# A change to a kernel

A Trainium2 kernel in Tile for eight cores. Each change is traced through the code before it is run; then its result is given, and at the end why.

## The inputs

From the reference program:

~~~python
kernel_name = 'mk_adaln_d1_jaxref_r8_1c12f7'
~~~

The reference program's inputs, by name, type and shape, before any split over the cores:

~~~text
L0_attn_hidden_states: bfloat16 [4, 512, 256]
L0_attn_Wq: bfloat16 [2048, 256]
L0_attn_bq: bfloat16 [2048]
L0_attn_Wk: bfloat16 [2048, 256]
L0_attn_bk: bfloat16 [2048]
L0_attn_Wv: bfloat16 [2048, 256]
L0_attn_bv: bfloat16 [2048]
L0_attn_Wo: bfloat16 [256, 2048]
L0_attn_bo: bfloat16 [256]
L0_ffn_W_fc: bfloat16 [1024, 256]
L0_ffn_W_proj: bfloat16 [256, 1024]
L0_c: bfloat16 [4, 256]
L0_wmod: bfloat16 [256, 1536]
~~~

## The kernel

This version passes the check below. Lines that stand in the diff are not repeated here, as marked.

~~~python
import numpy as np
import ml_dtypes
from concourse import mybir
import concourse.bass as bass
from concourse.libnrt import (
    PhysicalAddress,
    get_dma_mask_from_physical,
    logical_to_physical_core_id,
)
from concourse.masks import make_identity
F = mybir.dt.float32
B = mybir.dt.bfloat16
A = mybir.AluOpType
AF = mybir.ActivationFunctionType
X = mybir.AxisListType.X
# ... lines 16 to 22 stand in the diff
    return {
        "L0_attn_hidden_states": (bat, None, None),
        "L0_c": (bat, None),
        "L0_attn_Wq": ("hbm", None),
        "L0_attn_Wk": ("hbm", None),
        "L0_attn_Wv": ("hbm", None),
        "L0_attn_bq": ("hbm",),
        "L0_attn_bk": ("hbm",),
        "L0_attn_bv": ("hbm",),
        "L0_attn_Wo": (None, "hbm"),
        "L0_ffn_W_fc": (all8, None),
        "L0_ffn_W_proj": (None, all8),
    }
def _tables():
    d = np.arange(0, 128, 2, dtype=np.float32)
    inv = (1.0 / (np.float32(10000.0) ** (d / np.float32(128)))).astype(np.float32)
    fr = inv[:, None] * np.arange(512, dtype=np.float32)[None, :]
    cs = np.stack([np.cos(fr), np.sin(fr)], 1)
    cs = np.concatenate([cs, cs], 0).astype(ml_dtypes.bfloat16)
    sel = np.zeros((2, 128, 2), np.float32)
    sel[0, :, 0] = 1.0
    sel[1, :, 1] = 1.0
    return cs, sel
def kernel(tc, ins, outs):
    nc = tc.nc
    V, S, G, T = nc.vector, nc.scalar, nc.gpsimd, nc.tensor
    cs_np, sel_np = _tables()
    cs_d = nc.inline_tensor(cs_np, name="rope_tab")
    sel_d = nc.inline_tensor(sel_np, name="half_sel")
    x_d = ins["L0_attn_hidden_states"]
    Wq, Wk, Wv, Wo = (ins["L0_attn_W" + n] for n in "qkvo")
    bq, bk, bv, bo = (ins["L0_attn_b" + n] for n in "qkvo")
    Wfc, Wpj = ins["L0_ffn_W_fc"], ins["L0_ffn_W_proj"]
    c_d, wm_d = ins["L0_c"], ins["L0_wmod"]
    with (
        tc.tile_pool(name="const", bufs=1) as cp,
        tc.tile_pool(name="work", bufs=2) as wp,
        tc.tile_pool(name="pss", bufs=2, space=PSUM) as pS,
        tc.tile_pool(name="psp", bufs=2, space=PSUM) as pP,
        tc.tile_pool(name="psc", bufs=1, space=PSUM) as pC,
# ... lines 63 to 80 stand in the diff
        wk = cp.tile([128, 8, 256], B, name="wk")
        wv = cp.tile([128, 8, 256], B, name="wv")
        wo = cp.tile([128, 2, 1024], B, name="wo")
        wq_r = Wq[:, :].rearrange("(h d) i -> d h i", d=128)
# ... lines 85 to 158 stand in the diff
                for two in range(2):
                    ps = pS.tile([128, 2, 512], F, name="pj", tag="sp")
# ... lines 161 to 175 stand in the diff
                for half in range(2):
                    for k in range(2):
# ... lines 178 to 205 stand in the diff
                nh = 2 * np_
                W = 512 // np_
                sp = pS.tile([128, nh, W], F, name="sp", tag="sp")
                for q in range(np_):
                    p = p0 + q
                    for two in range(2):
                        for hh in range(2):
                            b0 = 64 * hh
                            T.matmul(sp[:, hh * np_ + q, 0:w], qk[b0 : b0 + 64, p, two, 0, 128 * j : 128 * j + 128], qk[b0 : b0 + 64, p, two, 1, 0:w], start=(two == 0), stop=False)
                    for hh in range(2):
                        T.matmul(sp[:, hh * np_ + q, 128 * j : w], idt[:], msk[:], start=False, stop=True)
# ... lines 217 to 249 stand in the diff
                    for q in range(nq):
                        for hh in range(2):
# ... lines 252 to 294 stand in the diff
                for k in range(2):
                    T.transpose(hp[:, k], x2[:, 128 * k : 128 * k + 128], idt[:])
# ... lines 297 to 302 stand in the diff
                    for r in range(4 * half, 4 * half + 4):
                        for k in range(2):
                            T.matmul(up[:, r], every[:, r, 128 * k : 128 * k + 128], h2[:, k], start=(k == 0), stop=(k == 1))
# ... lines 306 to 311 stand in the diff
                    T.matmul(gp[:], hq[:, r], hq[:, r], start=(r == 0), stop=(r == 7))
                for r in range(8):
                    T.matmul(fo[:], hq[:, r], w2g[:, r], start=(r == 0), stop=(r == 7))
                jk = wp.tile([128, 128], F, name="jk", tag="jk")
                sq = wp.tile([128, 2], F, name="sq", tag="sq")
# ... lines 317 to 323 stand in the diff
                    b0 = arm.logical % 128 - r
                    phys = [logical_to_physical_core_id(b0 + q, arm.node_id_4, trn_type="TRN2") for q in range(8)]
                    t0 = PhysicalAddress.from_phys(phys[0])
                    if r:
                        cc.remote_dma(fin[:, ci, r], fin[:, ci, 0], remote_sem=s_f[ci], pid=t0.pnc, routing_id=t0.rid, dma_engine_mask=get_dma_mask_from_physical(pa.phys, t0.phys))
                    else:
                        n = sum(bin(get_dma_mask_from_physical(q, t0.phys)).count("1") for q in phys[1:])
                        cc.wait_inc(s_f[ci], n, acquire=[fin[:, ci]])
# ... lines 332 to 436 stand in the diff
~~~

## The check

Each version is built for the chip and then run in the instruction-level simulator with its race detector on. The run must end, and the outputs must be finite and agree with the reference within bounds. A version can fail by a data race, a semaphore race, a deadlock, NaN or inf, wrong values, a read of memory that it has not written, or a refusal by the build. The simulator fills memory that was never written with NaN and refuses most reads of bytes that still belong to an earlier tile. Tile gives a tile its slot at its first write; tiles of one tag take their slots in the order in which the code first writes them, while other ready work may be reordered; a deadlock over slots is found when the kernel is built.

## Change 1, to the kernel above

~~~diff
--- before.py
+++ after.py
@@ -16,7 +16,10 @@
 POOL = mybir.EngineType.Pool
 PSUM = bass.MemoryType.PSUM
 SC = 128.0 ** -0.5
-CHUNKS = [(2, 3), (0, 1)]
+CHUNKS = [(0, 1), (2, 3)]
+ACT = mybir.EngineType.Activation
+DVE = mybir.EngineType.DVE
+PE = mybir.EngineType.PE
 def input_shard_spec():
     all8 = ("core_a", "core_b", "hbm")
     bat = ("core_a", "core_b")
@@ -63,18 +66,8 @@
     ):
         x_sb = cp.tile([128, 4, 256], B, name="x_sb")
         x_r = x_d[0].rearrange("(c p) i -> p c i", p=128)
-        nc.sync.dma_start(out=x_sb[:, 0:2], in_=x_r[:, 0:2])
         cT = cp.tile([128, 2], B, name="cT")
-        nc.scalar.dma_start(out=cT[:], in_=c_d[0].rearrange("(k p) -> p k", p=128), allow_slow_non_contiguous=True)
-        nc.sync.dma_start(out=x_sb[:, 2:4], in_=x_r[:, 2:4])
         rows = cp.tile([24, 128], B, name="rows")
-        for r0, bb in ((0, bq), (8, bk)):
-            for two in range(2):
-                nc.gpsimd.dma_start(
-                    out=rows[r0 + 4 * two : r0 + 4 * two + 4, :].rearrange("p (h d) -> p h d", h=2),
-                    in_=bb[:].rearrange("(p h two d) -> two p h d", h=2, two=2, d=64)[two],
-                )
-        nc.gpsimd.dma_start(out=rows[16:24, :], in_=bv[:].rearrange("(h d) -> h d", d=128))
         wm = cp.tile([128, 2, 1536], B, name="wm")
         wm_r = wm_d[:, :].rearrange("(k p) j -> p k j", p=128)
         wq = cp.tile([128, 8, 256], B, name="wq")
@@ -85,74 +78,89 @@
         wk_r = Wk[:, :].rearrange("(h d) i -> d h i", d=128)
         wv_r = Wv[:, :].rearrange("(h d) i -> d h i", d=128)
         cs = cp.tile([128, 2, 512], B, name="cs")
+        wfc = cp.tile([128, 256], B, name="wfc")
+        wpj = cp.tile([128, 2, 128], B, name="wpj")
+        bo_b = cp.tile([128, 256], B, name="bo_b")
+        sel = cp.tile([128, 2], F, name="sel")
+        pid = nc.sync.partition_id()
+        nc.sync.dma_start(out=x_sb[:, 0:2], in_=x_r[:, 0:2])
+        nc.scalar.dma_start(out=cT[:], in_=c_d[0].rearrange("(k p) -> p k", p=128), allow_slow_non_contiguous=True)
+        nc.sync.dma_start(out=x_sb[:, 2:4], in_=x_r[:, 2:4])
+        nc.scalar.dma_start(out=wk[:, 0:4], in_=wk_r[:, 0:4])
         nc.sync.dma_start(out=wq[:, 0:4], in_=wq_r[:, 0:4])
-        nc.scalar.dma_start(out=wk[:, 0:4], in_=wk_r[:, 0:4])
+        for r0, bb in ((0, bq), (8, bk), (16, bv)):
+            nc.scalar.dma_start(out=rows[r0 : r0 + 8, :], in_=bb[:].rearrange("(h d) -> h d", d=128))
         nc.sync.dma_start(out=wm[:, :, 0:512], in_=wm_r[:, :, 0:512])
+        nc.sync.dma_start(out=wfc[:], in_=Wfc[:, :])
+        nc.sync.dma_start(out=wpj[:], in_=Wpj[:, :].rearrange("(k p) h -> p k h", p=128))
         nc.sync.dma_start(out=cs[:], in_=cs_d[:])
-        nc.sync.dma_start(out=wv[:], in_=wv_r)
         nc.sync.dma_start(out=wq[:, 4:8], in_=wq_r[:, 4:8])
         nc.sync.dma_start(out=wk[:, 4:8], in_=wk_r[:, 4:8])
-        wfc = cp.tile([128, 256], B, name="wfc")
-        wpj = cp.tile([128, 2, 128], B, name="wpj")
-        nc.sync.dma_start(out=wfc[:], in_=Wfc[:, :])
-        nc.sync.dma_start(out=wpj[:], in_=Wpj[:, :].rearrange("(k p) h -> p k h", p=128))
+        nc.sync.dma_start(out=sel[:], in_=sel_d[bass.ds(pid % 2, 1)].rearrange("o p s -> p (o s)"))
+        nc.sync.dma_start(out=wv[:], in_=wv_r)
         nc.sync.dma_start(out=wm[:, :, 512:1536], in_=wm_r[:, :, 512:1536])
+        nc.sync.dma_start(out=bo_b[:], in_=bo[:].rearrange("(o j) -> o j", o=1).to_broadcast([128, 256]))
         nc.sync.dma_start(out=wo[:], in_=Wo[:, :].rearrange("(k p) o -> p k o", p=128))
-        bo_b = cp.tile([128, 256], B, name="bo_b")
-        nc.sync.dma_start(out=bo_b[:], in_=bo[:].rearrange("(o j) -> o j", o=1).to_broadcast([128, 256]))
-        sel = cp.tile([128, 2], F, name="sel")
-        pid = nc.sync.partition_id()
-        nc.sync.dma_start(out=sel[:], in_=sel_d[bass.ds(pid % 2, 1)].rearrange("o p s -> p (o s)"))
-        hf = cp.tile([128, 4], F, name="hf")
-        G.memset(hf[:], -0.5)
-        idt = cp.tile([128, 128], B, name="idt")
-        make_identity(nc, idt[:])
-        msk = cp.tile([128, 128], B, name="msk")
-        G.memset(msk[:], 0.0)
-        G.affine_select(out=msk[:], in_=msk[:], pattern=[[-1, 128]], compare_op=A.is_ge, fill=-1.0e9, base=0, channel_multiplier=1)
-        one1 = cp.tile([1, 128], B, name="one1")
-        G.memset(one1[:], 1.0)
         every = cp.tile([128, 8, 512], B, name="every")
         recv = cp.tile([128, 2, 256], B, name="recv")
         fin = cp.tile([128, 2, 8, 256], B, name="fin")
-        with tc.collective(replica_groups=[list(range(8))], shared_outs=[every[:], recv[:], fin[:]], sems=5) as cc:
+        with (
+            tc.manual_schedule(engines={PE, ACT, DVE, POOL}),
+            tc.collective(replica_groups=[list(range(8))], shared_outs=[every[:], recv[:], fin[:]], sems=5) as cc,
+        ):
             s_w, s_x, s_f = cc.sems[0], cc.sems[1:3], cc.sems[3:5]
+            hf = cp.tile([128, 4], F, name="hf")
+            jnk = cp.tile([1, 2], F, name="jnk")
+            idt = cp.tile([128, 128], B, name="idt")
+            msk = cp.tile([128, 128], B, name="msk")
+            one1 = cp.tile([1, 128], B, name="one1")
+            G.memset(hf[:], -0.5)
+            make_identity(nc, idt[:])
+            V.memset(jnk[:], 1.0)
+            S.activation(jnk[:, 0:1], jnk[:, 1:2], AF.Exp)
+            V.memset(one1[:], 1.0)
             ce = cp.tile([128, 2], F, name="ce")
             sT = cp.tile([128, 2], B, name="sT")
-            S.activation(ce[:], cT[:], AF.Exp, scale=-1.0)
-            V.tensor_scalar(ce[:], ce[:], 1.0, None, A.add)
-            V.reciprocal(ce[:], ce[:])
-            V.tensor_tensor(sT[:], ce[:], cT[:], A.mult)
+            sTb = cp.tile([128, 2, 128], B, name="sTb")
             st = cp.tile([128, 4, 6], F, name="st")
             mv = cp.tile([128, 4, 2], F, name="mv")
             rs = cp.tile([128, 4], F, name="rs")
             ve = cp.tile([128, 4], F, name="ve")
             xn = cp.tile([128, 4, 256], B, name="xn")
+            S.activation(ce[:], cT[:], AF.Exp, scale=-1.0)
             for c in range(4):
                 V.bn_stats(st[:, c], x_sb[:, c])
             for c in range(4):
                 V.bn_aggr(mv[:, c], st[:, c])
             V.tensor_scalar(ve[:], mv[:, :, 1], 1e-5, None, A.add)
-            G.tensor_tensor(rs[:], ve[:], hf[:], A.pow)
+            S.activation(rs[:], ve[:], AF.Sqrt)
+            S.activation(jnk[:, 0:1], jnk[:, 1:2], AF.Exp)
+            V.tensor_scalar(ce[:], ce[:], 1.0, None, A.add)
+            V.reciprocal(ce[:], ce[:])
+            V.tensor_tensor(sT[:], ce[:], cT[:], A.mult)
+            V.reciprocal(rs[:], rs[:])
             for c in range(4):
                 V.tensor_scalar(xn[:, c], x_sb[:, c], mv[:, c, 0:1], rs[:, c : c + 1], A.subtract, A.mult)
+            G.memset(msk[:], 0.0)
+            G.affine_select(out=msk[:], in_=msk[:], pattern=[[-1, 128]], compare_op=A.is_ge, fill=-1.0e9, base=0, channel_multiplier=1)
+            G.memset(fin[:, :, 1:8].bitcast(F), 0.0)
             wT = cp.tile([128, 4, 2, 2, 2, 2, 64], B, name="wT")
             wvT = cp.tile([128, 2, 1024], B, name="wvT")
             woT = cp.tile([128, 8, 256], B, name="woT")
             def wqk_T(p):
-                for wi, w in enumerate((wq, wk)):
+                for wi, w in ((1, wk), (0, wq)):
                     tp = pP.tile([128, 2, 2, 2, 64], B, name="tp", tag="ptp")
                     for k in range(2):
                         for h in range(2):
                             T.transpose(tp[:, k, h].rearrange("p a b -> p (a b)"), w[:, 2 * p + h, 128 * k : 128 * k + 128], idt[:])
                     for k in range(2):
-                        (S.copy if wi else V.tensor_copy)(wT[:, p, wi, k].rearrange("p two h d -> p h two d"), tp[:, k])
+                        (S.copy if k else V.tensor_copy)(wT[:, p, wi, k].rearrange("p two h d -> p h two d"), tp[:, k])
             def wv_T(half):
                 tp = pP.tile([128, 2, 4, 128], B, name="tp", tag="ptp")
                 for k in range(2):
                     for h in range(4):
                         T.transpose(tp[:, k, h], wv[:, 4 * half + h, 128 * k : 128 * k + 128], idt[:])
-                (S.copy if half else V.tensor_copy)(wvT[:, :, 512 * half : 512 * half + 512], tp[:].rearrange("p k h d -> p k (h d)"))
+                V.tensor_copy(wvT[:, :, 512 * half : 512 * half + 512], tp[:].rearrange("p k h d -> p k (h d)"))
             qk = cp.tile([128, 4, 2, 2, 512], B, name="qk")
             def qkproj(p):
                 raw = wp.tile([128, 2, 2, 512], B, name="raw", tag="raw")
@@ -161,15 +169,15 @@
                     for wi in range(2):
                         for k in range(2):
                             T.matmul(ps[:, wi], wT[:, p, wi, k, two].rearrange("p h d -> p (h d)"), hT[:, k], start=(k == 0), stop=(k == 1))
-                    S.activation(raw[:, two, 0], ps[:, 0], AF.Identity, bias=bqs[:, 4 * two + p : 4 * two + p + 1], scale=SC)
-                    S.activation(raw[:, two, 1], ps[:, 1], AF.Identity, bias=rT[:, 8 + 4 * two + p : 9 + 4 * two + p])
+                    S.activation(raw[:, two, 0], ps[:, 0], AF.Identity, bias=bqs[:, two, p : p + 1], scale=SC)
+                    S.activation(raw[:, two, 1], ps[:, 1], AF.Identity, bias=bqk[:, two, 4 + p : 5 + p])
                 t1 = wp.tile([128, 2, 2, 512], B, name="t1", tag="t1")
                 t2 = wp.tile([128, 2, 2, 512], B, name="t2", tag="t2")
-                r4 = raw[:].rearrange("p a b t -> p (a b) t")
-                V.tensor_tensor(t1[:].rearrange("p a b t -> p (a b) t"), r4, cs[:, 0:1].to_broadcast([128, 4, 512]), A.mult)
-                V.tensor_tensor(t2[:].rearrange("p a b t -> p (a b) t"), r4, cs[:, 1:2].to_broadcast([128, 4, 512]), A.mult)
+                for two in range(2):
+                    V.tensor_tensor(t1[:, two], raw[:, two], cs[:, 0:1].to_broadcast([128, 2, 512]), A.mult)
+                    V.tensor_tensor(t2[:, two], raw[:, two], cs[:, 1:2].to_broadcast([128, 2, 512]), A.mult)
+                (G if p else V).tensor_tensor(qk[:, p, 1], t1[:, 1], t2[:, 0], A.add)
                 V.tensor_tensor(qk[:, p, 0], t1[:, 0], t2[:, 1], A.subtract)
-                V.tensor_tensor(qk[:, p, 1], t1[:, 1], t2[:, 0], A.add)
             v_sb = cp.tile([128, 4, 1024], B, name="v_sb")
             def vproj(c):
                 ps = pS.tile([128, 2, 512], F, name="pv", tag="sp")
@@ -178,28 +186,108 @@
                         T.matmul(ps[:, half], hT[:, k, 128 * c : 128 * c + 128], wvT[:, k, 512 * half : 512 * half + 512], start=(k == 0), stop=(k == 1))
                 S.copy(v_sb[:, c], ps[:].rearrange("p a b -> p (a b)"))
             wqk_T(0)
-            rt_ps = pP.tile([128, 1024], B, name="rt_ps", tag="ptp")
-            T.transpose(rt_ps[:, 0:24], rows[:], idt[0:24, 0:24])
-            rT = cp.tile([128, 24], F, name="rT")
-            V.tensor_copy(rT[:], rt_ps[:, 0:24])
-            bqs = cp.tile([128, 8], F, name="bqs")
-            V.tensor_scalar(bqs[:], rT[:, 0:8], SC, None, A.mult)
             m_ps = pC.tile([128, 256], F, name="m_ps", tag="cx")
-            for j in range(4):
-                for k in range(2):
-                    T.matmul(m_ps[:, j : j + 1], wm[:, k, 128 * j : 128 * j + 128], sT[:, k : k + 1], start=(k == 0), stop=(k == 1))
+            for two in range(2):
+                for hh in range(2):
+                    T.matmul(m_ps[64 * hh : 64 * hh + 64, 16 + 8 * two : 24 + 8 * two], rows[:, 64 * two : 64 * two + 64], idt[0:24, hh:16:2], start=True, stop=True)
+            T.matmul(m_ps[:, 32:40], rows[:], idt[0:24, 16:24], start=True, stop=True)
+            bqk = cp.tile([128, 2, 8], F, name="bqk")
+            bqs = cp.tile([128, 2, 8], F, name="bqs")
+            bvb = cp.tile([128, 8], B, name="bvb")
             m1 = cp.tile([128, 4], F, name="m1")
-            V.tensor_copy(m1[:, 0:2], m_ps[:, 0:2])
-            V.tensor_scalar(m1[:, 2:4], m_ps[:, 2:4], 1.0, None, A.add)
             hT = cp.tile([128, 2, 512], B, name="hT")
             h_ps = pP.tile([128, 2, 512], B, name="h_ps", tag="ptp")
             for c in range(4):
                 for k in range(2):
                     T.transpose(h_ps[:, k, 128 * c : 128 * c + 128], xn[:, c, 128 * k : 128 * k + 128], idt[:])
+            for j in range(4):
+                for k in range(2):
+                    T.matmul(m_ps[:, j : j + 1], wm[:, k, 128 * j : 128 * j + 128], sT[:, k : k + 1], start=(k == 0), stop=(k == 1))
+            V.tensor_copy(m1[:, 0:2], m_ps[:, 0:2])
+            V.tensor_scalar(m1[:, 2:4], m_ps[:, 2:4], 1.0, None, A.add)
             V.tensor_scalar(hT[:, 0], h_ps[:, 0], m1[:, 2:3], m1[:, 0:1], A.mult, A.add)
             S.activation(hT[:, 1], h_ps[:, 1], AF.Identity, bias=m1[:, 1:2], scale=m1[:, 3:4])
-            items = [(3, 0, 1), (3, 1, 1), (3, 2, 1), (3, 3, 1), (2, 0, 1), (2, 1, 1), (2, 2, 1), (2, 3, 1), (1, 0, 2), (1, 2, 2), (0, 0, 4)]
-            state = {}
+            mb = m_ps[:, 16:32].rearrange("p (a b) -> p a b", a=2)
+            V.tensor_copy(bqk[:], mb)
+            V.tensor_scalar(bqs[:], mb, SC, None, A.mult)
+            V.tensor_copy(bvb[:], m_ps[:, 32:40])
+            V.tensor_copy(sTb[:], sT[:, :, None].to_broadcast([128, 2, 128]))
+            tern = cp.tile([128, 2, 256], B, name="tern")
+            mine = cp.tile([128, 512], B, name="mine")
+            def ternary(n):
+                src = (wfc[:], wpj[:].rearrange("p k h -> p (k h)"))[n]
+                g4 = lambda t: t.rearrange("p (g e) -> p g e", g=4)
+                s4 = wp.tile([128, 4], F, name="s4", tag="s4")
+                sb = wp.tile([128, 4], B, name="sb4", tag="sb4")
+                th = wp.tile([128, 2, 4], F, name="th", tag="th")
+                pos = wp.tile([128, 256], B, name="pos", tag="pos")
+                neg = wp.tile([128, 256], B, name="neg", tag="neg")
+                V.tensor_reduce(s4[:], g4(src), X, A.add, apply_absolute_value=True)
+                V.tensor_scalar(sb[:], s4[:], 1.0 / 64.0, 1e-8, A.mult, A.max)
+                V.tensor_scalar(th[:, 0], sb[:], 0.501953125, None, A.mult)
+                V.tensor_scalar(th[:, 1], sb[:], -0.501953125, None, A.mult)
+                V.tensor_tensor(g4(pos[:]), g4(src), th[:, 0, :, None].to_broadcast([128, 4, 64]), A.is_gt)
+                V.tensor_tensor(g4(neg[:]), g4(src), th[:, 1, :, None].to_broadcast([128, 4, 64]), A.is_lt)
+                G.tensor_tensor(pos[:], pos[:], neg[:], A.subtract)
+                G.tensor_tensor(g4(tern[:, n]), g4(pos[:]), sb[:, :, None].to_broadcast([128, 4, 64]), A.mult)
+            def gather_w():
+                tt_ps = pP.tile([128, 4, 128], B, name="tt_ps", tag="ptp")
+                for k in range(2):
+                    T.transpose(tt_ps[:, k], tern[:, 0, 128 * k : 128 * k + 128], idt[:])
+                    T.transpose(tt_ps[:, 2 + k], tern[:, 1, 128 * k : 128 * k + 128], idt[:])
+                S.copy(mine[:], tt_ps[:].rearrange("p a b -> p (a b)"))
+                inc = cc.remote_dma_broadcast_einops(every[:], mine[:], remote_sem=s_w, repeat="R p f -> S p R f")
+                cc.wait_inc(s_w, inc, acquire=[every[:]])
+            gg = cp.tile([128, 2, 256], B, name="gg")
+            m2 = cp.tile([128, 4], F, name="m2")
+            gr = cp.tile([128, 512], F, name="gr")
+            gm = cp.tile([128, 512], F, name="gm")
+            be = cp.tile([1, 256], B, name="be")
+            def gates():
+                g_ps = pS.tile([128, 2, 512], F, name="g_ps", tag="sp")
+                for gi, j0 in ((0, 512), (1, 1280)):
+                    for k in range(2):
+                        T.matmul(g_ps[:, 0, 256 * gi : 256 * gi + 256], sTb[:, k], wm[:, k, j0 : j0 + 256], start=(k == 0), stop=(k == 1))
+                for j in range(4):
+                    for k in range(2):
+                        T.matmul(g_ps[:, 1, j : j + 1], wm[:, k, 768 + 128 * j : 768 + 128 * j + 128], sT[:, k : k + 1], start=(k == 0), stop=(k == 1))
+                S.activation(gr[:], g_ps[:, 0], AF.Copy, scale=-1.0)
+                V.tensor_copy(m2[:, 0:2], g_ps[:, 1, 0:2])
+                V.tensor_scalar(m2[:, 2:4], g_ps[:, 1, 2:4], 1.0, None, A.add)
+                V.scalar_tensor_tensor(gm[:], g_ps[:, 0], 0.25, gr[:], A.max, A.max)
+                V.tensor_scalar(gr[:], g_ps[:, 0], 0.0, 2.0, A.is_ge, A.mult)
+                V.scalar_tensor_tensor(gg[:].rearrange("p a b -> p (a b)"), gr[:], 1.0, gm[:], A.subtract, A.mult)
+            def wo_T(hh):
+                tp = pP.tile([128, 4, 256], B, name="tp", tag="ptp")
+                for h in range(4):
+                    for k in range(2):
+                        T.transpose(tp[:, h, 128 * k : 128 * k + 128], wo[:, k, 128 * (4 * hh + h) : 128 * (4 * hh + h) + 128], idt[:])
+                V.tensor_tensor(woT[:, 4 * hh : 4 * hh + 4], tp[:], gg[:, 0:1].to_broadcast([128, 4, 256]), A.mult)
+            def bias_row():
+                be_ps = pC.tile([128, 256], F, name="be_ps", tag="cx")
+                for h in range(8):
+                    T.matmul(be_ps[0:1, 0:256], bvb[:, h : h + 1], woT[:, h], start=(h == 0), stop=(h == 7))
+                V.tensor_copy(be[:], be_ps[0:1, 0:256])
+            bases = [cp.tile([128, 256], F, name=f"base{ci}") for ci in range(2)]
+            gbo = cp.tile([128, 256], F, name="gbo")
+            def base_x(ci):
+                ja, jb = CHUNKS[ci]
+                tmp = wp.tile([128, 256], F, name="tmp", tag="tmp")
+                G.tensor_tensor(bases[ci][:], x_sb[:, ja], sel[:, 0:1].to_broadcast([128, 256]), A.mult)
+                G.tensor_tensor(tmp[:], x_sb[:, jb], sel[:, 1:2].to_broadcast([128, 256]), A.mult)
+                G.tensor_tensor(bases[ci][:], bases[ci][:], tmp[:], A.add)
+            def base_bo():
+                G.tensor_tensor(gbo[:], gg[:, 0], bo_b[:], A.mult)
+                for ci in range(2):
+                    G.tensor_tensor(bases[ci][:], bases[ci][:], gbo[:], A.add)
+            w2g = cp.tile([128, 8, 256], B, name="w2g")
+            def w2g_half(h):
+                G.tensor_tensor(w2g[:, 4 * h : 4 * h + 4], every[:, 4 * h : 4 * h + 4, 256:512], gg[:, 1:2].to_broadcast([128, 4, 256]), A.mult)
+            items = [(1, 0, 2), (1, 2, 2), (0, 0, 4), (2, 0, 1), (2, 1, 1), (2, 2, 1), (2, 3, 1), (3, 0, 1), (3, 1, 1), (3, 2, 1), (3, 3, 1)]
+            N = len(items)
+            Ps, Ls, Pns, PTs = {}, {}, {}, {}
+            cts = {}
+            fs = {}
             def scores(i):
                 j, p0, np_ = items[i]
                 w = 128 * (j + 1)
@@ -217,33 +305,36 @@
                 nm = wp.tile([128, 8], F, name="nm", tag="nm", bufs=4)
                 V.tensor_reduce(nm[:, 0:nh], sp[:, :, 0:w], X, A.max, negate=True)
                 P = wp.tile([128, nh, W], B, name="P", tag="P", bufs=3)
-                Pn = wp.tile([128, nh, W], B, name="Pn", tag="Pn", bufs=3)
                 l = wp.tile([128, 8], F, name="l", tag="l", bufs=4)
                 for h in range(nh):
                     S.activation(P[:, h, 0:w], sp[:, h, 0:w], AF.Exp, bias=nm[:, h : h + 1], accum_out=l[:, h : h + 1])
+                Ps[i], Ls[i] = P, l
+            def norm(i, eng):
+                j, p0, np_ = items[i]
+                w, nh, W = 128 * (j + 1), 2 * np_, 512 // np_
+                P, l = Ps[i], Ls[i]
+                Pn = wp.tile([128, nh, W], B, name="Pn", tag="Pn", bufs=3)
                 V.reciprocal(l[:, 0:nh], l[:, 0:nh])
-                G.tensor_tensor(Pn[:, :, 0:w], P[:, :, 0:w], l[:, 0:nh, None].to_broadcast([128, nh, w]), A.mult)
-                state[i] = Pn
+                eng.tensor_tensor(Pn[:, :, 0:w], P[:, :, 0:w], l[:, 0:nh, None].to_broadcast([128, nh, w]), A.mult)
+                Pns[i] = Pn
             def transp(i):
                 j, p0, np_ = items[i]
                 nh, nb = 2 * np_, j + 1
-                Pn = state[i]
+                Pn = Pns[i]
                 tp = pP.tile([128, nh, 4 // np_, 128], B, name="ptp", tag="ptp")
                 for h in range(nh):
                     for b in range(nb):
                         T.transpose(tp[:, h, b], Pn[:, h, 128 * b : 128 * b + 128], idt[:])
                 PT = wp.tile([128, nh, 4 // np_, 128], B, name="PT", tag="PT", bufs=2)
                 V.tensor_copy(PT[:, :, 0:nb], tp[:, :, 0:nb])
-                state[i] = PT
+                PTs[i] = PT
             def context(i):
                 j, p0, np_ = items[i]
                 nb = j + 1
-                PT = state[i]
+                PT = PTs[i]
                 if p0 == 0:
-                    op = pC.tile([128, 256], F, name="op", tag="op")
-                    state["op", j] = op
-                    T.matmul(op[:], one1[:], be[:], start=True, stop=False)
-                op = state["op", j]
+                    cts[j] = wp.tile([128, 8, 128], B, name="ct", tag="ct")
+                ct = cts[j]
                 for q0 in range(0, np_, 2):
                     nq = min(2, np_)
                     cx = pC.tile([128, 2 * nq, 128], F, name="cx", tag="cx")
@@ -252,43 +343,50 @@
                             h = 2 * (p0 + q0 + q) + hh
                             for b in range(nb):
                                 T.matmul(cx[:, 2 * q + hh], v_sb[:, b, 128 * h : 128 * h + 128], PT[:, hh * np_ + q0 + q, b], start=(b == 0), stop=(b == nb - 1))
-                    cxs = wp.tile([128, 2 * nq, 128], B, name="cxs", tag="cxs", bufs=3)
-                    S.copy(cxs[:], cx[:])
-                    for q in range(2 * nq):
-                        h = 2 * (p0 + q0) + q
-                        T.matmul(op[:], cxs[:, q], woT[:, h], start=False, stop=(h == 7))
-                if p0 + np_ == 4:
-                    finish_tile(j)
-            def finish_tile(j):
-                ci = 0 if j >= 2 else 1
-                ja, jb = CHUNKS[ci]
-                op = state["op", j]
+                    S.copy(ct[:, 2 * (p0 + q0) : 2 * (p0 + q0) + 2 * nq], cx[:])
+            def out_proj(j):
+                ci = j // 2
+                ix = j - CHUNKS[ci][0]
+                ct = cts[j]
+                op = pC.tile([128, 256], F, name="op", tag="op")
+                T.matmul(op[:], one1[:], be[:], start=True, stop=False)
+                for h in range(8):
+                    T.matmul(op[:], ct[:, h], woT[:, h], start=False, stop=(h == 7))
+                own, oth = sel[:, ix : ix + 1], sel[:, 1 - ix : 2 - ix]
                 base = bases[ci]
-                if j == jb:
+                if ("snd0", ci) not in fs:
                     snd0 = wp.tile([128, 256], F, name="snd0", tag="snd0")
-                    state["snd0", ci] = snd0
-                    V.tensor_scalar(snd0[:], op[:], sel[:, 0:1], None, A.mult)
-                    V.scalar_tensor_tensor(base[:], op[:], sel[:, 1:2], base[:], A.mult, A.add)
+                    fs["snd0", ci] = snd0
+                    V.tensor_scalar(snd0[:], op[:], oth, None, A.mult)
+                    V.scalar_tensor_tensor(base[:], op[:], own, base[:], A.mult, A.add)
                     return
                 snd = wp.tile([128, 256], B, name="snd", tag="snd")
-                V.scalar_tensor_tensor(snd[:], op[:], sel[:, 1:2], state["snd0", ci][:], A.mult, A.add)
+                V.scalar_tensor_tensor(snd[:], op[:], oth, fs["snd0", ci][:], A.mult, A.add)
                 for arm in tc.SwitchCoreId([POOL], n=128):
                     pa = arm.pa
                     cc.remote_dma(recv[:, ci], snd[:], remote_sem=s_x[ci], pid=pa.pnc ^ 1, routing_id=pa.rid, dma_engine_mask=get_dma_mask_from_physical(pa.phys, pa.phys ^ 1))
                 cc.wait_inc(s_x[ci], 16, acquire=[recv[:, ci]])
-                V.scalar_tensor_tensor(base[:], op[:], sel[:, 0:1], base[:], A.mult, A.add)
+                V.scalar_tensor_tensor(base[:], op[:], own, base[:], A.mult, A.add)
+            def rstd(dst, src, last):
+                if last:
+                    S.activation(dst, src, AF.Sqrt)
+                    V.reciprocal(dst, dst)
+                else:
+                    G.tensor_tensor(dst, src, hf[:, 0:1], A.pow)
+            def ffn_a(ci):
                 x1 = wp.tile([128, 256], F, name="x1", tag="x1")
-                V.tensor_tensor(x1[:], base[:], recv[:, ci], A.add)
-                state["x1", ci] = x1
-            def ffn(ci):
-                x1 = state["x1", ci]
+                V.tensor_tensor(x1[:], bases[ci][:], recv[:, ci], A.add)
                 st2 = wp.tile([128, 6], F, name="st2", tag="st2")
                 mv2 = wp.tile([128, 2], F, name="mv2", tag="mv2")
                 ve2 = wp.tile([128, 2], F, name="ve2", tag="ve2")
                 V.bn_stats(st2[:], x1[:])
                 V.bn_aggr(mv2[:], st2[:])
                 V.tensor_scalar(ve2[:, 0:1], mv2[:, 1:2], 1e-5, None, A.add)
-                G.tensor_tensor(ve2[:, 1:2], ve2[:, 0:1], hf[:, 0:1], A.pow)
+                rstd(ve2[:, 1:2], ve2[:, 0:1], ci == 1)
+                fs["x1", ci], fs["ln", ci] = x1, (mv2, ve2)
+            def ffn_b(ci):
+                x1 = fs["x1", ci]
+                mv2, ve2 = fs["ln", ci]
                 x2 = wp.tile([128, 256], B, name="x2", tag="x2")
                 V.tensor_scalar(x2[:], x1[:], mv2[:, 0:1], ve2[:, 1:2], A.subtract, A.mult)
                 hp = pP.tile([128, 2, 128], B, name="hp", tag="ptp")
@@ -297,6 +395,9 @@
                 h2 = wp.tile([128, 2, 128], B, name="h2", tag="h2")
                 V.tensor_scalar(h2[:, 0], hp[:, 0], m2[:, 2:3], m2[:, 0:1], A.mult, A.add)
                 S.activation(h2[:, 1], hp[:, 1], AF.Identity, bias=m2[:, 1:2], scale=m2[:, 3:4])
+                fs["h2", ci] = h2
+            def ffn_c(ci):
+                h2 = fs["h2", ci]
                 hq = wp.tile([128, 8, 128], B, name="hq", tag="hq")
                 up = pS.tile([128, 8, 128], F, name="up", tag="sp")
                 for half in range(2):
@@ -306,6 +407,9 @@
                     rl = wp.tile([128, 4, 128], B, name="rl", tag="rl")
                     S.activation(rl[:], up[:, 4 * half : 4 * half + 4], AF.Relu)
                     V.tensor_tensor(hq[:, 4 * half : 4 * half + 4], rl[:], rl[:], A.mult)
+                fs["hq", ci] = hq
+            def ffn_d(ci):
+                x1, hq = fs["x1", ci], fs["hq", ci]
                 gp = pC.tile([128, 128], F, name="gp", tag="cx")
                 fo = pC.tile([128, 256], F, name="fo", tag="op")
                 for r in range(8):
@@ -317,7 +421,11 @@
                 V.tensor_tensor(jk[:], gp[:], idt[:], A.mult)
                 V.reduce_sum(sq[:, 0:1], jk[:], axis=X)
                 V.tensor_scalar(sq[:, 0:1], sq[:, 0:1], 1.0 / 1024.0, 1.1920928955078125e-07, A.mult, A.add)
-                G.tensor_tensor(sq[:, 1:2], sq[:, 0:1], hf[:, 0:1], A.pow)
+                rstd(sq[:, 1:2], sq[:, 0:1], ci == 1)
+                fs["fo", ci] = (fo, sq)
+            def ffn_e(ci):
+                x1 = fs["x1", ci]
+                fo, sq = fs["fo", ci]
                 V.scalar_tensor_tensor(fin[:, ci, 0], fo[:], sq[:, 1:2], x1[:], A.mult, A.add)
                 for arm in tc.SwitchCoreId([POOL], n=512):
                     pa, r = arm.pa, arm.logical % 8
@@ -332,105 +440,89 @@
                 j0 = CHUNKS[ci][0]
                 o_r = outs[0].rearrange("b (c p) i -> p b c i", p=128)
                 f_r = fin[:, ci].rearrange("p (b h) i -> p b h i", h=2)
-                for h, eng in enumerate((nc.sync, nc.scalar)):
+                for h, eng in enumerate((nc.sync, nc.scalar if ci else nc.sync)):
                     eng.dma_start(out=o_r[:, :, j0 + h], in_=f_r[:, :, h])
             qkproj(0)
+            ternary(0)
+            ternary(1)
             wqk_T(1)
             qkproj(1)
+            gather_w()
+            wqk_T(2)
             wv_T(0)
             wv_T(1)
+            scores(0)
+            qkproj(2)
+            base_x(0)
+            wqk_T(3)
             vproj(0)
             vproj(1)
-            scores(0)
-            wqk_T(2)
-            qkproj(2)
+            norm(0, G)
+            qkproj(3)
+            gates()
             vproj(2)
             vproj(3)
+            base_x(1)
+            base_bo()
+            wo_T(0)
+            wo_T(1)
             scores(1)
-            wqk_T(3)
-            qkproj(3)
-            sTb = cp.tile([128, 2, 128], B, name="sTb")
-            V.tensor_copy(sTb[:], sT[:, :, None].to_broadcast([128, 2, 128]))
-            g_ps = pS.tile([128, 2, 512], F, name="g_ps", tag="sp")
-            for gi, j0 in ((0, 512), (1, 1280)):
-                for k in range(2):
-                    T.matmul(g_ps[:, 0, 256 * gi : 256 * gi + 256], sTb[:, k], wm[:, k, j0 : j0 + 256], start=(k == 0), stop=(k == 1))
-            for j in range(4):
-                for k in range(2):
-                    T.matmul(g_ps[:, 1, j : j + 1], wm[:, k, 768 + 128 * j : 768 + 128 * j + 128], sT[:, k : k + 1], start=(k == 0), stop=(k == 1))
-            gr = cp.tile([128, 512], F, name="gr")
-            gm = cp.tile([128, 512], F, name="gm")
-            gg = cp.tile([128, 2, 256], B, name="gg")
-            m2 = cp.tile([128, 4], F, name="m2")
-            V.tensor_copy(m2[:, 0:2], g_ps[:, 1, 0:2])
-            V.tensor_scalar(m2[:, 2:4], g_ps[:, 1, 2:4], 1.0, None, A.add)
-            S.activation(gr[:], g_ps[:, 0], AF.Copy, scale=-1.0)
-            V.scalar_tensor_tensor(gm[:], g_ps[:, 0], 0.25, gr[:], A.max, A.max)
-            V.tensor_scalar(gr[:], g_ps[:, 0], 0.0, 2.0, A.is_ge, A.mult)
-            V.scalar_tensor_tensor(gg[:].rearrange("p a b -> p (a b)"), gr[:], 1.0, gm[:], A.subtract, A.mult)
-            tern = cp.tile([128, 2, 256], B, name="tern")
-            src = [wfc[:], wpj[:].rearrange("p k h -> p (k h)")]
-            for n in range(2):
-                s4 = wp.tile([128, 4], F, name="s4", tag="s4")
-                V.tensor_reduce(s4[:], src[n].rearrange("p (g e) -> p g e", g=4), X, A.add, apply_absolute_value=True)
-                sb = wp.tile([128, 4], B, name="sb4", tag="sb4")
-                V.tensor_scalar(sb[:], s4[:], 1.0 / 64.0, 1e-8, A.mult, A.max)
-                th = wp.tile([128, 4], F, name="th", tag="th")
-                V.tensor_scalar(th[:], sb[:], 0.501953125, None, A.mult)
-                thn = wp.tile([128, 4], F, name="thn", tag="thn")
-                V.tensor_scalar(thn[:], sb[:], -0.501953125, None, A.mult)
-                pos = wp.tile([128, 256], B, name="pos", tag="pos")
-                neg = wp.tile([128, 256], B, name="neg", tag="neg")
-                w3 = src[n].rearrange("p (g e) -> p g e", g=4)
-                g4 = lambda t: t.rearrange("p (g e) -> p g e", g=4)
-                V.tensor_tensor(g4(pos[:]), w3, th[:, :, None].to_broadcast([128, 4, 64]), A.is_gt)
-                V.tensor_tensor(g4(neg[:]), w3, thn[:, :, None].to_broadcast([128, 4, 64]), A.is_lt)
-                G.tensor_tensor(pos[:], pos[:], neg[:], A.subtract)
-                G.tensor_tensor(g4(tern[:, n]), g4(pos[:]), sb[:, :, None].to_broadcast([128, 4, 64]), A.mult)
-            tt_ps = pP.tile([128, 4, 128], B, name="tt_ps", tag="ptp")
-            for k in range(2):
-                T.transpose(tt_ps[:, k], tern[:, 0, 128 * k : 128 * k + 128], idt[:])
-                T.transpose(tt_ps[:, 2 + k], tern[:, 1, 128 * k : 128 * k + 128], idt[:])
-            mine = cp.tile([128, 512], B, name="mine")
-            S.copy(mine[:], tt_ps[:].rearrange("p a b -> p (a b)"))
-            inc = cc.remote_dma_broadcast_einops(every[:], mine[:], remote_sem=s_w, repeat="R p f -> S p R f")
-            cc.wait_inc(s_w, inc, acquire=[every[:]])
-            for hh in range(2):
-                tp = pP.tile([128, 4, 256], B, name="tp", tag="ptp")
-                for h in range(4):
-                    for k in range(2):
-                        T.transpose(tp[:, h, 128 * k : 128 * k + 128], wo[:, k, 128 * (4 * hh + h) : 128 * (4 * hh + h) + 128], idt[:])
-                V.tensor_tensor(woT[:, 4 * hh : 4 * hh + 4], tp[:], gg[:, 0:1].to_broadcast([128, 4, 256]), A.mult)
-            bvb = cp.tile([128, 8], B, name="bvb")
-            V.tensor_copy(bvb[:], rT[:, 16:24])
-            be_ps = pC.tile([128, 256], F, name="be_ps", tag="cx")
-            for h in range(8):
-                T.matmul(be_ps[0:1, 0:256], bvb[:, h : h + 1], woT[:, h], start=(h == 0), stop=(h == 7))
-            be = cp.tile([1, 256], B, name="be")
-            V.tensor_copy(be[:], be_ps[0:1, 0:256])
-            gbo = cp.tile([128, 256], F, name="gbo")
-            G.tensor_tensor(gbo[:], gg[:, 0], bo_b[:], A.mult)
-            bases = []
-            for ci, (ja, jb) in enumerate(CHUNKS):
-                base = cp.tile([128, 256], F, name=f"base{ci}")
-                tmp = wp.tile([128, 256], F, name="tmp", tag="tmp")
-                G.tensor_tensor(base[:], x_sb[:, ja], sel[:, 0:1].to_broadcast([128, 256]), A.mult)
-                G.tensor_tensor(tmp[:], x_sb[:, jb], sel[:, 1:2].to_broadcast([128, 256]), A.mult)
-                G.tensor_tensor(base[:], base[:], tmp[:], A.add)
-                G.tensor_tensor(base[:], base[:], gbo[:], A.add)
-                bases.append(base)
-            G.memset(fin[:, :, 1:8], 0.0)
-            w2g = cp.tile([128, 8, 256], B, name="w2g")
-            n = len(items)
+            bias_row()
+            scores(2)
+            norm(1, G)
             transp(0)
-            for i in range(n):
-                if i + 2 < n:
-                    scores(i + 2)
-                if i + 1 < n:
-                    transp(i + 1)
-                if i == 5:
-                    G.tensor_tensor(w2g[:], every[:, :, 256:512], gg[:, 1:2].to_broadcast([128, 8, 256]), A.mult)
-                context(i)
-                if i == 8:
-                    ffn(0)
-            ffn(1)
+            w2g_half(0)
+            scores(3)
+            norm(2, G)
+            context(0)
+            transp(1)
+            w2g_half(1)
+            scores(4)
+            norm(3, G)
+            context(1)
+            transp(2)
+            out_proj(1)
+            scores(5)
+            norm(4, G)
+            context(2)
+            transp(3)
+            out_proj(0)
+            scores(6)
+            norm(5, G)
+            context(3)
+            transp(4)
+            ffn_a(0)
+            scores(7)
+            norm(6, G)
+            context(4)
+            transp(5)
+            ffn_b(0)
+            scores(8)
+            norm(7, G)
+            context(5)
+            ffn_c(0)
+            transp(6)
+            scores(9)
+            norm(8, G)
+            context(6)
+            transp(7)
+            ffn_d(0)
+            scores(10)
+            norm(9, G)
+            context(7)
+            ffn_e(0)
+            out_proj(2)
+            transp(8)
+            norm(10, V)
+            S.activation(jnk[:, 0:1], jnk[:, 1:2], AF.Sqrt)
+            context(8)
+            transp(9)
+            context(9)
+            transp(10)
+            context(10)
+            out_proj(3)
+            ffn_a(1)
+            ffn_b(1)
+            ffn_c(1)
+            ffn_d(1)
+            ffn_e(1)
~~~

### Trace

1. Hunks, in order.
 - `CHUNKS` flips to `[(0, 1), (2, 3)]`; engine names are added.
 - Loads are regrouped. `rows` becomes three `[8,128]` loads on the scalar queue; `sel`, `wfc`, `wpj`, `wv`, `bo_b` move.
 - `tc.manual_schedule(engines={PE, ACT, DVE, POOL})` wraps the body. `jnk` is new, `rs` uses Sqrt plus reciprocal, and the `fin` memset moves early.
 - `wqk_T` splits one `ptp` tile between ACT and DVE.
 - `qkproj` uses new bias tiles; one add moves to Pool for p>0.
 - Bias matmuls go into `m_ps` (tag `cx`); `rt_ps` and `rT` vanish.
 - `ternary`, `gather_w`, `gates`, `wo_T`, `bias_row`, `base_*` and `w2g_half` become functions. `items` is reordered.
 - `norm` splits from `scores`. `ct` (tag `ct`) replaces `cxs`; `out_proj` replaces `finish_tile`.
 - `ffn` splits into a to e, with `rstd`. Half the final store changes queue. A hand-written call order ends the kernel.

2. Bias layout. `rows[r0:r0+8]` holds heads as rows: q 0-7, k 8-15, v 16-23. With `idt[0:24, hh:16:2]` the columns select rows hh, hh+2, ..., hh+14. For hh=1 these are q heads 1,3,5,7, then k heads 1,3,5,7. The output goes to partitions 64·hh, columns `16+8*two`. So `bqk[64hh+d, two, p]` is bq of head 2p+hh, element 64·two+d, and index 4+p is bk. The readers `bqs[:, two, p:p+1]` and `bqk[:, two, 4+p:5+p]` match the wT order `p two h d`. The v product over columns 16:24 gives `bvb[d,h]`, as `bias_row` needs.

3. Do the many `start=True` matmuls in the `m_ps` bank destroy one another? The Trainium skill's PSUM page says such a matmul clears bits over the bank and its quadrants, not data. Each bias matmul is complete in one instruction, and each `j` pair finishes before the next begins. Nothing returns to add to a cleared column. The outputs at partitions 0 and 64 have M=64; every row position starts at 0. All reads of `m_ps` follow, and they are all on DVE. No fault.

4. PSUM space. `sp` tiles are 4 KiB, two banks, two buffers: four banks. `ptp` takes two; `cx` and `op` one each. The total is eight. `g_ps` is `[128,2,512]` fp32 and also fits two banks.

5. In `wqk_T`, `(S.copy if k else V.tensor_copy)` reads one 1 KiB tile from two engines. Could this be a bank collision? Both reads are of one tile in one bank, and the tile framework serializes a same-bank pair of two engines within a tensor. `h_ps` is read likewise. In `gates`, ACT reads `g_ps[:,0]`, and DVE's `gm` on that bank needs `gr` from it; the m2 reads are in the other bank. Closed by dependency.

6. With fixed order on four engines, can a slot be needed before an older holder's reader has been issued? Every dependency points to an earlier line, so only slots matter.
 - `sp`: each of pj, pv, sp, g_ps and up is fully read inside its own function.
 - `ptp`: the tp tiles, `tt_ps` and `hp` are read inside their function. `h_ps` is read before any later `ptp` tile is written.
 - `cx`: `m_ps` is last read at `bvb`, before `be_ps`; that is read by `be`; then each context tile by `S.copy`; `gp` by `jk`.
 - `op`: op(1), op(0), fo(0), op(2), op(3), fo(1). `fo` is read in `ffn_e(0)`, called just before `out_proj(2)`. Had those two been swapped, the single slot would have locked; they are not.

7. SBUF rings. P (3): after `scores(2)` P1 and P2 are live, `norm(1)` frees P1, then `scores(3)`. In the middle, `scores(7)` sees P6 live. At the end `scores(10)` sees P9. Pn (3): `norm(1)` precedes `transp(0)`, so two are live; at the end Pn9 and Pn10. l and nm have four each. PT (2): `transp(1)` comes after `context(0)`; `transp(9)` after `context(8)`. `ct` (2): j=1 at context(0), j=0 at context(2), j=2 at context(3), after `out_proj(1)` and `out_proj(0)`; j=3 at context(7). `snd0`, `snd`, x1, mv2, ve2, h2, hq and sq have one per ci in two slots. No cycle.

8. Are values read before their writer? `scores(0)` is (1,0,2), needing pairs 0 and 1 (qkproj(0), (1) done). `scores(1)` needs pairs 2 and 3; qkproj(3) is earlier. context(0) needs v chunks 0 and 1; context(3), j=2, needs chunk 2: all four vproj precede. `gates` precedes `base_bo`, `wo_T`, `w2g_half`, `ffn_b`. `bias_row` precedes `out_proj(1)`. `w2g_half` follows the wait on `s_w`. `one1`, `hf`, `idt`, `msk` and `jnk` are written near the top; each reader is later.

9. Context columns. Item 0 fills ct heads 0-3 and item 1 heads 4-7. Item 2 does q0=0 and q0=2, four heads each. For np_=1 each item fills two heads, p0=3 giving 6 and 7. So all eight are written before `out_proj`.

10. Exchange with flipped order. For j=1, ci=0, ix=1: own is `sel[:,1:2]`, oth `sel[:,0:1]`. A core with sel=[1,0] keeps x of ja and puts op(1) into `snd0`; then j=0 adds `oth`=0 and own=1 into base. For chunk (2,3), j=2 comes first with ix=0: own is sel0, so op(2) enters base, and j=3 enters `snd` with oth=sel0. Both chunks come out right on both halves. The store uses `j0 = CHUNKS[ci][0]`, following the flip.

11. `fin` is memset early by Pool while peers later write core 0's `fin`. Could a peer's write come first? A peer sends only after its result used `every`, which waited for core 0's broadcast. That broadcast carries `mine`, built from `tern`, whose Pool instructions follow the memset. The Trainium skill says a Pool instruction does not hold back the next across Q7 cores, so FIFO order alone is weak. But the local store of `fin[:, ci, 0]` touches other bytes, and the transposes of `tern` wait for those Pool instructions, so the remaining order rests on this chain through `mine` to the broadcast. In the earlier code the memset stood later than the broadcast, so the move loosens nothing. The bitcast halves 256 bf16 to 128 fp32 at 512-byte offsets: aligned.

12. Waits across cores. `s_w` is waited on after each core's own send. `s_x[0]`, `s_x[1]` and the two `s_f` stay separate, one use each. Core 0 may block in `ffn_e(0)`, but its own sends for chunk 0 came earlier, so peers can reach theirs. No circular wait.

13. New operands. Pool's `qk` add, `norm`, `base_x` and `w2g_half` use SBUF only. `gr` and `jnk` are legal for ACT. `rstd` with Sqrt then reciprocal equals the power -0.5; epsilon keeps the input positive. The Trainium skill's recommended route for rsqrt is reciprocal with Sqrt. `qkproj` broadcasts match `[128,2,512]`.

14. Forecast: no printed line produces a fault. The riskiest new access is the single-slot `op` use under fixed order, closed by `ffn_e(0)` standing before `out_proj(2)`. What remains is how the builder treats the manual schedule and the `fin` handshake, which the printed lines do not show. A pass is expected.

Verdict before the run: it passes the check (chance of passing: 77 in 100).

### Result

The version passed the check.

## Why change 1 passed

A near version deadlocked:

~~~text
concourse.bass_interp.DeadlockException: Deadlock detected!
Tile op_1102 (needed by I-1103, InstMatmult from kernel.py::352) is waiting for a slot of tag 'op' (without tag= or offset=, a tile's tag is its name) of pool 'psc' (bufs=1); all of that tag's slots are held by fo_1079.
If the tiles on a line above must be live at the same time, raise bufs= for their tag or give some of them another tag.
Core 0, ins I-1104, InstMatmult from kernel.py::354 deadlocked waiting for instruction I-1103, InstMatmult from kernel.py::352 to start in instruction I-1104
[cut]
~~~

From that version to this one:

~~~diff
--- before.py
+++ after.py
@@ -508,8 +508,9 @@
             transp(7)
             ffn_d(0)
-            out_proj(2)
             scores(10)
             norm(9, G)
             context(7)
+            ffn_e(0)
+            out_proj(2)
             transp(8)
             norm(10, V)
@@ -517,5 +518,4 @@
             context(8)
             transp(9)
-            ffn_e(0)
             context(9)
             transp(10)
~~~

The place where the change could most easily have broken is the single slot of tag `op` in pool `psc` (`bufs=1`). Both `op` in `out_proj` and `fo` in `ffn_d` use it. Splitting `ffn` leaves `fo` live from `ffn_d(0)` until `ffn_e(0)` reads it in `V.scalar_tensor_tensor(fin[:, ci, 0], fo[:], sq[:, 1:2], x1[:], A.mult, A.add)`. `tc.manual_schedule` lists PE, ACT, DVE and POOL, so the call order fixes these engines' order.

In this version `ffn_e(0)` stands directly before `out_proj(2)`. Its inputs `fo`, `sq` and `x1` come from earlier calls, so DVE can read `fo` and free the slot before the first `op` matmul needs it.

The near version called `out_proj(2)` straight after `ffn_d(0)` and `ffn_e(0)` only after `transp(9)`. The message says `op_1102` waits for a slot of tag `op` held by `fo_1079`. By the code, that matmul blocks PE, the DVE line `V.tensor_scalar(snd0[:], op[:], oth, None, A.mult)` waits for it, and the read of `fo` stands behind that line on DVE: a cycle. The message names the two tiles; the DVE part is read from the code. The deciding rule comes from the message and the code's order: a slot's last reader must not be queued behind work that needs that slot.

The trace in hindsight. The forecast was right. Step 6 decided it: it lists `op(1), op(0), fo(0), op(2), op(3), fo(1)` and says that with the two calls swapped "the single slot would have locked", which the near run bears out.

Step 1, "Half the final store changes queue", is false: only h=1 of ci=0 moves from scalar to sync, one of four DMAs.

Step 12, "Core 0 may block in `ffn_e(0)`", is too wide: `cc.wait_inc` as written executes nothing and holds no engine; in `ffn_e(0)` it is the stores of `fin[:, ci]` that wait.

Step 14 left the manual schedule and the `fin` handshake open. The pass settles both for the simulator; a chip run is not run.

To carry over. When a hand-fixed call order splits a function that holds a tile of a one-buffer tag, list that tag's first writes and last readers in call order. Check that each last reader comes, on its engine, before any instruction that depends on the next holder.
